# A change to a kernel

A Trainium2 kernel in raw Bass for eight cores. Each change is traced through the code before it is run; then its result is given, and at the end why.

## The inputs

From the reference program:

~~~python
kernel_name = 'mk_xattn_ffn_d2_seqx_r8_2c94a7'
~~~

The reference program's inputs, by name, type and shape, before any split over the cores:

~~~text
x: float32 [32, 128, 128]
ctx_1024: float32 [32, 128, 128]
L0_xattn_Wq: float32 [128, 128]
L0_xattn_bq: float32 [128]
L0_xattn_Wk: float32 [128, 128]
L0_xattn_bk: float32 [128]
L0_xattn_Wv: float32 [128, 128]
L0_xattn_bv: float32 [128]
L0_xattn_Wo: float32 [128, 128]
L0_xattn_bo: float32 [128]
L0_ffn_clip_x: float32 [1]
L0_ffn_clip_down: float32 [1]
L0_ffn_w_gate: float32 [352, 128]
L0_ffn_w_up: float32 [352, 128]
L0_ffn_w_down: float32 [128, 352]
L1_xattn_Wq: float32 [128, 128]
L1_xattn_Wk: float32 [128, 128]
L1_xattn_Wv: float32 [128, 128]
L1_xattn_bv: float32 [128]
L1_xattn_Wo: float32 [128, 128]
L1_xattn_bo: float32 [128]
L1_ffn_gate_w: float32 [16, 128]
L1_ffn_expert_bias: float32 [16]
L1_ffn_w1: float32 [16, 128, 128]
L1_ffn_w2: float32 [16, 128, 128]
L1_ffn_w3: float32 [16, 128, 128]
L1_ffn_sw1: float32 [128, 128]
L1_ffn_sw2: float32 [128, 128]
L1_ffn_sw3: float32 [128, 128]
~~~

## The kernel

This version passes the check below. Parts that the changes do not touch are left out, as marked.

~~~python
from contextlib import ExitStack, contextmanager
import concourse.bass as bass
from concourse import mybir
F32 = mybir.dt.float32
F16 = mybir.dt.float16
BF16 = mybir.dt.bfloat16
ALU = mybir.AluOpType
ACT = mybir.ActivationFunctionType
AX = mybir.AxisListType
P = 128
B = 32
S = 128
D = 128
H = 16
DK = D // H
HG = 4
NG = H // HG
CB = 4
CT = CB * S
NC = B // CB
CORES = 8
OWN = NC // CORES
OB = B // CORES
# ... lines 24 to 27 left out
E = 16
TOPK = 4
R = HG * DK
MROW = 3 * R
# ... lines 32 to 37 left out
EPS = 1e-5
# ... lines 39 to 41 left out
BIG = 1e30
LOSCALE = 2048.0
# ... lines 44 to 51 left out
def build(nc, x, ctxT, w, consts, outT):
    ds = bass.ds
    with ExitStack() as top:
        def sb(name, shape, dt=F32):
            return top.enter_context(nc.sbuf_tensor(name, shape, dt))
        def sem(name):
            return top.enter_context(nc.semaphore(name))
        X = sb("X", [P, B, D])
        XOWN = sb("XOWN", [P, OB, D])
        STATS = sb("STATS", [P, 2, B, 6])
        MV0, MV1 = sb("MV0", [P, B, 2]), sb("MV1", [P, B, 2])
        CMX = sb("CMX", [P, NC])
        MEAN = sb("MEAN", [P, OB])
        RSTD = sb("RSTD", [P, OB])
        VAR, NWS = sb("VAR", [P, OB]), sb("NWS", [P, OB])
        CONST = sb("CONST", [P, 3, CB])
        packed = sb("packed", [P, PACKED])
        identf = packed[:, 0:P]
# ... lines 70 to 78 left out
        onesf = sb("onesf", [P, P])
# ... lines 80 to 82 left out
        HL = sb("HL", [P, 2, 4, CT], F16)
# ... lines 84 to 89 left out
        HOWN = sb("HOWN", [P, NI, CT])
        EXPERTS = E + 1
        n_w = EXPERTS * D
        w_hi, w_lo = (sb(f"experts_{part}", [P, 3 * n_w], F16) for part in ("hi", "lo"))
        SEL = sb("SEL", [P, E, P], F16)
        GW = sb("GW", [P, E])
        EB = sb("EB", [P, E])
        sel_col = sb("sel_col", [P, E])
        PS = top.enter_context(nc.psum_tensor("PS", [P, 8 * 512], F32))
        bank = [PS[:, n * 512:(n + 1) * 512] for n in range(8)]
        def chunk_root(dve, moments, b, step):
            nc.vector.tensor_copy(MEAN[:, :], moments[:, b:b + CB, 0])
            nc.vector.tensor_scalar(VAR[:, :], moments[:, b:b + CB, 1], EPS, None, ALU.add).then_inc(step, 1)
            dve.wait_ge(step, 2)
            nc.vector.tensor_tensor(NWS[:, :], RSTD[:, :], RSTD[:, :], ALU.mult).then_inc(step, 1)
            dve.wait_ge(step, 3)
            nc.vector.scalar_tensor_tensor(NWS[:, :], NWS[:, :], -0.5, VAR[:, :], ALU.mult, ALU.mult).then_inc(step, 1)
# ... lines 107 to 112 stand in the diff
        q_hi, q_lo, k_hi, k_lo = range(4)
        RING_V = 3
        V_SLOT1 = NC % RING_V
        def k_stores(scratch, u):
            rows = scratch.rearrange("(m n d) t -> m d n t", n=3, d=DK)
            return [(rows[:, :, n, :], HL[:, u, part, :]) for n, part in ((0, k_hi), (2, k_hi), (1, k_lo))]
        def q_stores(scratch, u):
            rows = scratch.rearrange("(m n d) t -> m d n t", n=3, d=DK)
            return [(rows[:, :, n, :], HL[:, u, part, :]) for n, part in ((0, q_hi), (1, q_hi), (2, q_lo))]
        def k_loads(scratch, u):
            return [(KP[u][0:MROW, :, :], scratch.rearrange("(g r) t -> r g t", g=NG))]
        def q_loads(scratch, u):
            rows = scratch.rearrange("(g h r) t -> h r g t", g=NG, h=HG)
            step = MROW // HG
            return [(QD[u][step * h:step * (h + 1), :, h, :], rows[h]) for h in range(HG)]
        K_PIECE, V_PIECE, XT_PIECE, Q_PIECE = range(4)
# ... lines 129 to 135 stand in the diff
            nb = B if first else OB
            chunks = nb // CB
            TL = 3 if first else OB
            if first:
                PIECES = [(4 * c + p - (5 if c else 9), c, p) for c in range(chunks) for p in range(4)]
                PIECES += [(4 * chunks + p - 5, chunks, p) for p in (K_PIECE, V_PIECE)]
            else:
                PIECES = []
            order = {(c, p): n for n, (_, c, p) in enumerate(PIECES)}
# ... lines 145 to 154 left out
            LAST = nb + TL + 3
# ... lines 156 to 167 left out
            with ExitStack() as own:
                def osb(name, shape, dt=F32):
                    return own.enter_context(nc.sbuf_tensor(f"{name}{L}", shape, dt))
                XN = osb("XN", [P, 2, CB, D])
# ... lines 172 to 211 left out
                with nc.Block() as block:
# ... lines 213 to 290 left out
                    def _(pool):
                        count = [0]
                        def link(ins):
                            count[0] += 1
                            ins.then_inc(pstep, 1)
                            pool.wait_ge(pstep, count[0])
                        def normalise(which, moments, aggregated, c, out, done):
                            b = slice(c * CB, (c + 1) * CB)
                            full = [P, CB, D]
                            var, mean = moments[:, b, 1], moments[:, b, 0]
                            v, r = NWT[:, which, 0, :], NWT[:, which, 1, :]
                            pool.wait_ge(aggregated, (c + 1) * CB)
                            link(nc.gpsimd.tensor_tensor(v, var, CONST[:, 0, :], ALU.add))
                            link(nc.gpsimd.tensor_tensor(r, v, CONST[:, 1, :], ALU.pow))
                            link(nc.gpsimd.tensor_tensor(v, v, r, ALU.mult))
                            link(nc.gpsimd.tensor_tensor(v, v, r, ALU.mult))
                            link(nc.gpsimd.tensor_tensor(v, v, CONST[:, 1, :], ALU.mult))
                            link(nc.gpsimd.tensor_tensor(v, v, CONST[:, 2, :], ALU.add))
                            link(nc.gpsimd.tensor_tensor(r, r, v, ALU.mult))
                            link(nc.gpsimd.tensor_tensor(out, X[:, b, :], mean.unsqueeze(2).to_broadcast(full), ALU.subtract))
                            nc.gpsimd.tensor_tensor(out, out, r.unsqueeze(2).to_broadcast(full), ALU.mult).then_inc(done, 1)
# ... lines 312 to 325 left out
                        def split_weights(n):
                            a, b = (("w1", "sw1"), ("w3", "sw3"), ("w2", "sw2"))[n]
                            hi, lo = (part[:, n * n_w:(n + 1) * n_w] for part in (w_hi, w_lo))
# ... lines 329 to 332 left out
                        def load_weights(n):
# ... lines 334 to 336 left out
                            raw = w_raw[:, :].rearrange("p (e i) -> p e i", i=D)
                            pool.dma_start(raw[:, 0:E, :], w[a]).then_inc(w_in, 16)
                            pool.dma_start(raw[:, E, :], w[b]).then_inc(w_in, 16)
                        if first:
# ... lines 341 to 354 left out
                                    if s == 7 + 8 * n:
                                        split_weights(n)
                            own_power(pool, last_root)
# ... lines 358 to 363 stand in the diff
                            n = order[c, p]
                            u = q_slot(c)
                            out = piece_bank(c, p)
                            if not first or n >= 4 and (c, p) != (1, V_PIECE):
                                wait(pe, kept, n)
                                wait(pe, low, sum(order[cp] < n for cp in LOWS))
                            if first and (c, p) == (1, V_PIECE):
                                pe.wait_ge(kept, order[0, XT_PIECE] + 1)
# ... lines 372 to 375 left out
                            weights = 1 if not first or c == chunks else 0
# ... lines 377 to 387 left out
                        def scores(b, half):
                            c = b // CB
                            u, tok = q_slot(c), slice(b % CB * S, (b % CB + 1) * S)
                            at = max_bank(b, half)
# ... lines 392 to 486 left out
                        for s in range(START, LAST):
# ... lines 488 to 490 left out
                            if first and 0 <= s < TL:
                                warm(WARM_FILL)
                            if not first and alive(s):
                                warm(WARM_STEP)
                            if alive(t_):
# ... lines 496 to 501 stand in the diff
                                turn_maxima(s - 1)
                            if alive(o):
                                product_v(o)
# ... lines 505 to 514 left out
                            if first and s == LAST - 1:
                                pe.wait_ge(maxed, 2 * nb)
# ... lines 517 to 521 left out
                            if alive(t_):
                                scores_T(t_, 3)
                            if alive(o - 1):
# ... lines 525 to 530 stand in the diff
                            u = q_slot(c)
                            weights = 1 if not first or c == chunks else 0
                            act.wait_ge(piece_mm, order[c, p] + 1)
                            src = piece_bank(c, p)
                            if p == XT_PIECE:
                                ins = nc.scalar.copy(XNT[:, u, :], src)
                            if p in (K_PIECE, Q_PIECE):
                                part, bias = (k_hi, 1) if p == K_PIECE else (q_hi, 0)
                                if first and c >= 2:
                                    if p == K_PIECE:
                                        act.wait_ge(stored_k[u], 48 * (c // 2))
                                        act.wait_ge(spread, c - 1)
# ... lines 543 to 617 left out
                    def _(dve):
# ... lines 619 to 625 left out
                        def make_low(c, p):
                            weights = 1 if not first or c == chunks else 0
                            u = q_slot(c)
                            part, bias = (k_hi, 1) if p == K_PIECE else (q_hi, 0)
                            dve.wait_ge(kept, order[c, p] + 1)
                            nc.vector.scalar_tensor_tensor(HL[:, u, part + 1, :], piece_bank(c, p), bqk[:, weights, bias:bias + 1],
                                                           HL[:, u, part, :], ALU.add, ALU.subtract).then_inc(low, 1)
# ... lines 633 to 641 left out
                        def normalise(b):
                            dve.wait_ge(turned, b + 1)
                            wait(dve, of_turned, b - 1)
                            out = bank[6][:, 0:2 * S].rearrange("p (h v) -> p h v", v=HV)
                            nc.vector.reciprocal(REC[:, b % 2, :].unsqueeze(2), out[:, :, DK:DK + 1]).then_inc(recd, 1)
                            dve.wait_ge(recd, b + 1)
                            nc.vector.tensor_tensor(OQ[:, b % 2, :].rearrange("p (h d) -> p h d", d=DK), out[:, :, 0:DK],
                                                    REC[:, b % 2, :].unsqueeze(2).to_broadcast([P, H, DK]),
                                                    ALU.mult).then_inc(normed, 1)
# ... lines 651 to 690 left out
                        for s in range(START, LAST):
# ... lines 692 to 694 left out
                            if s == (START + OB if first else nb):
                                wait(dve, maxed, 0 if first else 2 * nb)
                                nc.vector.memset(bank[4][:, 0:2 * S], 0.0).then_inc(otz, 1)
# ... lines 698 to 709 left out
                            for b in stats_step.get(s, []):
                                moments_in(b)
                                if b == OB - 1:
                                    dve.wait_ge(agg0, OB)
# ... lines 714 to 719 stand in the diff
                            for c, p in at_step.get(s, []):
                                if (c, p) in low_order:
                                    make_low(c, p)
# ... lines 723 to 728 left out
                        if first:
# ... lines 730 to 735 left out
                            dve.wait_ge(agg1, nb)
# ... lines 737 to 761 left out
        ones_set, padded, made = sem("ones_set"), sem("short_tiles_padded"), sem("bias_operands_made")
# ... lines 763 to 777 left out
        def prepare_vector(dve):
            nc.vector.memset(CONST[:, 0, :], EPS)
            nc.vector.memset(CONST[:, 1, :], -0.5)
            nc.vector.memset(CONST[:, 2, :], 1.5)
            nc.vector.memset(onesf[:, :], 1.0).then_inc(const_made, 1)
            nc.vector.memset(WR[ROWS[-1]:P, NI - 1:2 * NI:NI, :], 0.0).then_inc(padded, 1)
        def prepare_biases(dve):
            dve.wait_ge(packed_in, 16 * len(packed_loads))
# ... lines 786 to 794 stand in the diff
                ins = nc.vector.tensor_scalar(BVW[:, L, :], identf, 0.0, bvc[:, L:L + 1], ALU.mult, ALU.add)
            ins.then_inc(made, 1)
        def prepare_pool(pool, root):
# ... lines 798 to 805 left out
            pool.wait_ge(root, 2)
            nc.gpsimd.memset(KP[1][MROW:MROW + 1, :, :], MSCALE).then_inc(rows_set[1], 1)
            pool.wait_ge(rows_set[1], 1)
        def ffn_weights_vector(dve):
            count = [0]
            def link(ins):
                count[0] += 1
                ins.then_inc(chain, 1)
# ... lines 814 to 835 left out
            def round_down():
                link(nc.vector.tensor_scalar(WDR[:, :], WDR[:, :], ISW[:, 2 * NI:], MAGIC, ALU.mult, ALU.add))
            def clip_tiles():
                linked()
                nc.vector.tensor_scalar(WR[:, :, :], WR[:, :, :], MAGIC, QMAX, ALU.subtract, ALU.min).then_inc(quantised, 1)
            def clip_down():
                nc.vector.tensor_scalar(WDR[:, :], WDR[:, :], MAGIC, QMAX, ALU.subtract, ALU.min).then_inc(quantised, 1)
# ... lines 843 to 856 stand in the diff
                link(nc.vector.tensor_scalar(SIG[:, :], SIG[:, :], 1.0, None, ALU.add))
            def sigmoid():
                linked()
                link(nc.vector.reciprocal(SIG[:, :], SIG[:, :]))
            return [largest, largest_down, scales, inverses, round_tiles(0), round_tiles(1), round_down, clip_tiles,
                    clip_down, diagonal, select_columns, select(0), select(1), sigmoid_sum, sigmoid]
        def ffn_weights_tensor(pe):
# ... lines 864 to 871 left out
            nc.tensor.matmul(bank[5][:, D:2 * D], onesf[:, :], sd_diag[:, :], start=True, stop=True).then_inc(w_turned, 1)
# ... lines 873 to 879 left out
        def ffn():
            LAST_TILE = NI - 1
            TURN, MUL = 1, 2
            RING = 4
            up_bank = bank[2:2 + RING]
            with ExitStack() as own:
                def osb(name, shape, dt=F32):
                    return own.enter_context(nc.sbuf_tensor(name, shape, dt))
# ... lines 888 to 901 left out
                turned, xq = sem("x_turned"), sem("x_integers")
                gate_mm, up_mm, silu = sem("gate_mm"), sem("up_mm"), sem("silu_done")
# ... lines 904 to 927 left out
                with nc.Block() as block:
# ... lines 929 to 931 left out
                        def link(ins):
                            count[0] += 1
                            ins.then_inc(step, 1)
                            dve.wait_ge(step, count[0])
# ... lines 936 to 1047 left out
                        def gate_up(*which):
                            def stage(n):
                                for i in which:
                                    m, rows = n * NI + i, ROWS[i]
                                    if i == 0:
                                        pe.wait_ge(xq, n + 1)
                                    if m >= 2:
                                        pe.wait_ge(silu, m - 1)
                                    nc.tensor.matmul(bank[m % 2][0:rows, :], WGT[:, 0, P * i:P * i + rows], XQ[:, n % 2, :],
                                                     start=True, stop=True).then_inc(gate_mm, 1)
                                    up_read(pe, m - RING)
                                    nc.tensor.matmul(up_bank[m % RING][0:rows, :], WGT[:, 1, P * i:P * i + rows],
                                                     XQ[:, n % 2, :], start=True, stop=True).then_inc(up_mm, 1)
                            return stage
# ... lines 1062 to 1077 left out
                    def _(act):
                        def round_input(n):
                            if n >= 2:
                                act.wait_ge(turned, n - 1)
                            xn = XOWN[:, :, :] if n < OWN else X[:, n * CB:(n + 1) * CB, :]
# ... lines 1083 to 1088 left out
                        def gate_silu(*which):
                            def stage(n):
                                for i in which:
                                    m, rows = n * NI + i, ROWS[i]
                                    act.wait_ge(gate_mm, m + 1)
# ... lines 1094 to 1096 left out
                                    if i == LAST_TILE:
                                        act.wait_ge(up_mm, m + 1)
                                        product_done(act, m - 2 * NI)
                                        nc.scalar.copy(UL[0:rows, n % 2, :], up_bank[m % RING][0:rows, :]).then_inc(up_kept, 1)
# ... lines 1101 to 1108 left out
                        nc.scalar.activation(HQ[:, 1, :], HOWN[:, 1, :], ACT.Copy, bias=-MAGIC).then_inc(h_ints, 1)
        W1, W3, W2 = ([part[:, n * n_w:(n + 1) * n_w].rearrange("p (e i) -> p e i", i=D) for part in (w_hi, w_lo)]
                      for n in range(3))
        def moe():
# ... lines 1113 to 1137 stand in the diff
                HH, HL = (osb(n, [P, SLOTS, TOK], F16) for n in ("HH", "HLE"))
                YT = osb("YT", [P, TOK])
                xn, turned, x_kept, x_hi, x_lo = (sem(f"m_{n}") for n in ("normed", "turned", "xt_kept", "x_hi", "x_lo"))
                logits, chain, ex = sem("m_logits"), sem("router_chain"), sem("router_exp")
# ... lines 1142 to 1217 stand in the diff
                            down_mm(j)
                    @block.scalar
                    def _(act):
                        def make_silu(j):
                            act.wait_ge(gate_mm, j + 1)
                            if j >= 2:
# ... lines 1224 to 1259 stand in the diff
                            make_low(nc.gpsimd, j).then_inc(hid_lo, 1)
                    @block.vector
                    def _(dve):
                        count = [0]
                        def link(ins):
                            count[0] += 1
                            ins.then_inc(chain, 1)
                            dve.wait_ge(chain, count[0])
                        def make_product(j):
                            dve.wait_ge(up_mm, j + 1)
                            dve.wait_ge(silu, j + 1)
                            if j >= RING:
                                dve.wait_ge(hid, j - RING + 1)
                            nc.vector.tensor_tensor(HU[:, j % RING, :], bank[2 + j % 2][:, :], SL[:, j % 2, :],
                                                    ALU.mult).then_inc(product, 1)
                        def gate(j):
# ... lines 1276 to 1301 stand in the diff
                        link(nc.vector.memset(T8[:, :, TOPK:], -BIG))
# ... lines 1303 to 1341 stand in the diff
        ffn()
        layer(1)
        moe()
def kernel(**inputs):
# ... lines 1346 to 1351 left out
    hidden = i[:, None] <= i[None, :]
    hidden[0, 0] = False
# ... lines 1354 to 1373 left out
    for core in range(CORES):
# ... lines 1375 to 1382 left out
    outT = nc.dram_tensor("outT", (D, OB * S), F32, kind="ExternalOutput").ap()
# ... lines 1384 to 1388 left out
~~~

## The check

Each version is built for the chip and then run in the instruction-level simulator with its race detector on. The run must end, and the outputs must be finite and agree with the reference within bounds. A version can fail by a data race, a semaphore race, a deadlock, NaN or inf, wrong values, a read of memory that it has not written, or a refusal by the build. The simulator fills memory that was never written with NaN and refuses most reads of bytes that still belong to an earlier tile.

## Change 1, to the kernel above

~~~diff
--- before.py
+++ after.py
@@ -107,6 +107,24 @@
             dve.wait_ge(step, 4)
             nc.vector.scalar_tensor_tensor(RSTD[:, :], NWS[:, :], 1.5, RSTD[:, :], ALU.add, ALU.mult).then_inc(step, 1)
             dve.wait_ge(step, 5)
+        def begin_root(moments, b, batches, step):
+            nc.vector.tensor_copy(MEAN[:, batches], moments[:, b + batches.start:b + batches.stop, 0])
+            nc.vector.tensor_scalar(VAR[:, batches], moments[:, b + batches.start:b + batches.stop, 1], EPS, None,
+                                    ALU.add).then_inc(step, 1)
+        def part_power(pool, batches, step):
+            pool.wait_ge(step, 1)
+            nc.gpsimd.tensor_tensor(RSTD[:, batches], VAR[:, batches], CONST[:, 1, batches], ALU.pow).then_inc(step, 1)
+        def finish_root(dve, batches, step):
+            r, v, n = RSTD[:, batches], VAR[:, batches], NWS[:, batches]
+            dve.wait_ge(step, 2)
+            nc.vector.tensor_tensor(n, r, r, ALU.mult).then_inc(step, 1)
+            dve.wait_ge(step, 3)
+            nc.vector.scalar_tensor_tensor(n, n, -0.5, v, ALU.mult, ALU.mult).then_inc(step, 1)
+            dve.wait_ge(step, 4)
+            nc.vector.scalar_tensor_tensor(r, n, 1.5, r, ALU.add, ALU.mult).then_inc(step, 1)
+            dve.wait_ge(step, 5)
+        EARLY, FINAL = slice(0, OB - 1), slice(OB - 1, OB)
+        early_root, final_root = sem("early_root_moe"), sem("final_root_moe")
         def own_power(pool, step):
             pool.wait_ge(step, 1)
             nc.gpsimd.tensor_tensor(RSTD[:, :], VAR[:, :], CONST[:, 1, :], ALU.pow).then_inc(step, 1)
@@ -129,7 +147,7 @@
         WEIGHTS_FROM = B - 1
         LEAD = 11
         WARM_START, WARM_FILL, WARM_FFN, WARM_DOWN, WARM_L1, WARM_MOE = 10, 3, 5, 7, 9, 5
-        WARM_AFTER_DOWN, WARM_STEP = 11, 1
+        WARM_AFTER_DOWN, WARM_STEP, WARM_TAIL, WARM_HEAD = 11, 1, 2, 2
         def layer(L):
             t = f"L{L}"
             first = L == 0
@@ -358,6 +376,7 @@
                         else:
                             own_power(pool, root)
                             add_bias(0)
+                            part_power(pool, EARLY, early_root)
                     @block.tensor
                     def _(pe):
                         def piece(c, p):
@@ -496,6 +515,8 @@
                                 scores_T(t_, 0)
                             if alive(o - 2):
                                 project_out(o - 2)
+                            if not first and o == nb:
+                                warm(WARM_TAIL, bank[5][:, 0:P])
                             if alive(t_):
                                 scores_T(t_, 1)
                             if alive(s - 1) and not late(s):
@@ -525,6 +546,8 @@
                                 turn_normed(o - 1)
                             if alive(o):
                                 turn_out(o)
+                            if not first and o >= nb - 1:
+                                warm(2 * WARM_TAIL if s == LAST - 1 else WARM_TAIL, bank[5][:, 0:P])
                     @block.scalar
                     def _(act):
                         def keep_piece(c, p):
@@ -714,6 +737,12 @@
                                     normalise_own()
                             if alive(o - 2):
                                 moments_out(o - 2)
+                            if not first and o - 2 == OB - 2:
+                                dve.wait_ge(agg1, OB - 1)
+                                begin_root(MV1, 0, EARLY, early_root)
+                            if not first and o - 2 == OB - 1:
+                                dve.wait_ge(agg1, OB)
+                                begin_root(MV1, 0, FINAL, final_root)
                             for c in range(chunks + 1 if first else 0):
                                 if s == (4 * c - 4 if c > 1 else (-8, TL)[c]):
                                     spread_k(c)
@@ -786,9 +815,9 @@
             for L in range(2):
                 ins = nc.vector.tensor_scalar(BVW[:, L, :], identf, 0.0, bvc[:, L:L + 1], ALU.mult, ALU.add)
             ins.then_inc(made, 1)
-        def warm(matmuls):
+        def warm(matmuls, at=bank[7][:, 3 * P:4 * P]):
             for _ in range(matmuls):
-                nc.tensor.matmul(bank[7][:, 3 * P:4 * P], onesf[:, :], onesf[:, :], start=True, stop=True)
+                nc.tensor.matmul(at, onesf[:, :], onesf[:, :], start=True, stop=True)
         def prepare_biases(dve):
             dve.wait_ge(packed_in, 16 * len(packed_loads))
             for L in range(2):
@@ -843,14 +872,14 @@
             def diagonal():
                 nc.vector.tensor_scalar(sd_diag[:, :], identf, SW[:, 2 * NI:], None, ALU.mult).then_inc(sd_made, 1)
             def select_columns():
-                link(nc.vector.scalar_tensor_tensor(sel_col[:, :], identf[:, E:2 * E], 1.0 / LOSCALE,
-                                                    identf[:, 0:E], ALU.mult, ALU.add))
+                link(nc.vector.tensor_tensor(sel_col[:, :], identf[:, E:2 * E], identf[:, 0:E], ALU.add))
             def select(part):
                 def stage():
                     if part == 0:
                         linked()
                     e = slice(part * E // 2, (part + 1) * E // 2)
-                    nc.vector.tensor_copy(SEL[:, e, :], sel_col[:, e].unsqueeze(2).to_broadcast([P, E // 2, P]))
+                    nc.vector.tensor_scalar(SEL[:, e, :], sel_col[:, e].unsqueeze(2).to_broadcast([P, E // 2, P]),
+                                            1.0 / LOSCALE, None, ALU.mult)
                 return stage
             def sigmoid_sum():
                 dve.wait_ge(expd, 1)
@@ -1113,25 +1142,33 @@
             TOK = OB * S
             EN = E + 1
             SHARED = E
-            order = [SHARED] + list(range(E))
-            AHEAD = 5
+            AHEAD, LEAD_END = 7, 4
             RING = AHEAD + 2
             SLOTS = 4
-            POOL_LOWS = EN - 2
+            SPREAD_ROWS = 2 * E
+            BY_DVE = (EN - 3, EN - 1)
+            by_pool = [j for j in range(EN) if j not in BY_DVE]
+            PARTS = [slice(0, (OB - 1) * S), slice((OB - 1) * S, TOK)]
+            PART_BATCHES = [range(OB - 1), range(OB - 1, OB)]
+            YHALF = [slice(0, TOK // 2), slice(TOK // 2, TOK)]
+            gate_ups_at, made = [], AHEAD
+            for j in range(EN):
+                upto = min(EN, j + 1 + max(LEAD_END, AHEAD - j // 2))
+                gate_ups_at.append(range(made, max(made, upto)))
+                made = max(made, upto)
             with ExitStack() as own:
                 def osb(name, shape, dt=F32):
                     return own.enter_context(nc.sbuf_tensor(name, shape, dt))
-                XN = osb("XNR", [P, OB, D])
+                XN = XOWN
                 XT = osb("XTR", [P, TOK])
                 XH, XL = osb("XHR", [P, TOK], F16), osb("XLR", [P, TOK], F16)
                 T8 = osb("T8", [P, OB, 8])
-                RAW, ABOVE, EQ, SC = (osb(n, [P, OB, E]) for n in ("RAW", "ABOVE", "EQ", "SC"))
+                SC, SI, EX, EQ = (osb(n, [P, OB, E]) for n in ("SC", "SI", "EX", "EQ"))
                 BI, CUT = osb("BI", [P, OB, E + TOPK]), osb("CUT", [P, OB, E + TOPK])
                 CNT = osb("CNT", [P, OB])
-                GH = osb("GH", [P, OB, E], F16)
-                GP = osb("GP", [P, OB, 2 * E])
+                GG = osb("GG", [P, OB, 2 * E], F16)
                 GT = osb("GT", [P, TOK], F16)
-                SG, SD = osb("SG", [P, OB, E]), osb("SD", [P, OB, E])
+                identh = osb("identh", [P, P], F16)
                 SL = osb("SLE", [P, 2, TOK])
                 HU = osb("HU", [P, RING, TOK])
                 HE = osb("HE", [P, SLOTS, TOK])
@@ -1142,76 +1179,102 @@
                 gates, g_turned, g_kept = sem("gates"), sem("gates_turned"), sem("gates_kept")
                 gate_mm, up_mm, spread, down = sem("e_gate_mm"), sem("e_up_mm"), sem("gates_spread"), sem("e_down_mm")
                 silu, product, hid = sem("e_silu"), sem("e_product"), sem("e_hidden")
-                hid_hi, hid_lo, hid_lo_last = sem("e_hidden_hi"), sem("e_hidden_lo"), sem("e_hidden_lo_last")
-                yk, stored = sem("y_kept"), sem("out_stored")
-                root = sem("own_root_moe")
+                hid_hi, hid_lo, hid_lo_dve = sem("e_hidden_hi"), sem("e_hidden_lo"), sem("e_hidden_lo_dve")
+                yk, yk_dve, stored = sem("y_kept"), sem("y_kept_dve"), sem("out_stored")
+                ident_made, padded_gates = sem("half_identity"), sem("gates_padded")
                 full = [P, OB, E]
                 ybank, gbanks, rbank = bank[4], (bank[5], bank[6]), bank[7]
+                idle = bank[3][:, 0:P]
+                xbanks = (bank[7], bank[6])
                 def low_made(eng, j):
-                    if j < POOL_LOWS:
-                        eng.wait_ge(hid_lo, j + 1)
+                    if j in BY_DVE:
+                        eng.wait_ge(hid_lo_dve, BY_DVE.index(j) + 1)
                     else:
-                        eng.wait_ge(hid_lo_last, j + 1 - POOL_LOWS)
+                        eng.wait_ge(hid_lo, by_pool.index(j) + 1)
+                def hidden(j):
+                    return HU[:, j % RING, :] if j == SHARED else HE[:, j % SLOTS, :]
                 def make_low(engine, j):
-                    return engine.tensor_tensor(HL[:, j % SLOTS, :], HE[:, j % SLOTS, :], HH[:, j % SLOTS, :], ALU.subtract)
+                    return engine.tensor_tensor(HL[:, j % SLOTS, :], hidden(j), HH[:, j % SLOTS, :], ALU.subtract)
                 with nc.Block() as block:
                     @block.tensor
                     def _(pe):
+                        def matmul(out, weights, moving, first, last):
+                            return nc.tensor.matmul(out, weights, moving, start=first, stop=last, skip_group_check=True)
                         def split_product(out, weights, e, hi, lo, first, last):
-                            nc.tensor.matmul(out, weights[0][:, e, :], hi, start=first, stop=False, skip_group_check=True)
-                            nc.tensor.matmul(out, weights[0][:, e, :], lo, start=False, stop=False, skip_group_check=True)
-                            return nc.tensor.matmul(out, weights[1][:, e, :], hi, start=False, stop=last,
-                                                    skip_group_check=True)
+                            matmul(out, weights[0][:, e, :], hi, first, False)
+                            matmul(out, weights[0][:, e, :], lo, False, False)
+                            return matmul(out, weights[1][:, e, :], hi, False, last)
                         def gate_up(j):
-                            k, e = j % 2, order[j]
+                            k = j % 2
                             if j >= 2:
                                 pe.wait_ge(silu, j - 1)
-                            split_product(bank[k][:, :], W1, e, XH[:, :], XL[:, :], True, True).then_inc(gate_mm, 1)
+                            split_product(bank[k][:, :], W1, j, XH[:, :], XL[:, :], True, True).then_inc(gate_mm, 1)
                             if j >= 2:
                                 pe.wait_ge(product, j - 1)
-                            split_product(bank[2 + k][:, :], W3, e, XH[:, :], XL[:, :], True, True).then_inc(up_mm, 1)
+                            split_product(bank[2 + k][:, :], W3, j, XH[:, :], XL[:, :], True, True).then_inc(up_mm, 1)
+                        def first_highs():
+                            pe.wait_ge(x_hi, 2)
+                            for k, weights in ((0, W1), (2, W3)):
+                                for part in range(2):
+                                    matmul(bank[k][:, :], weights[part][:, 0, :], XH[:, :], part == 0, False)
+                        def first_lows():
+                            pe.wait_ge(x_lo, 2)
+                            matmul(bank[0][:, :], W1[0][:, 0, :], XL[:, :], False, True).then_inc(gate_mm, 1)
+                            matmul(bank[2][:, :], W3[0][:, 0, :], XL[:, :], False, True).then_inc(up_mm, 1)
+                        def turn_x(part):
+                            for b in PART_BATCHES[part]:
+                                pe.wait_ge(xn, b + 1)
+                                ins = nc.tensor.transpose(xbanks[part][:, b * S:(b + 1) * S], XN[:, b, :], identf)
+                            ins.then_inc(turned, 1)
+                        def route(part):
+                            pe.wait_ge(x_kept, part + 1)
+                            for b in PART_BATCHES[part]:
+                                ins = nc.tensor.matmul(gbanks[0][:, b * E:(b + 1) * E], XT[:, b * S:(b + 1) * S], GW[:, :],
+                                                       start=True, stop=True)
+                            ins.then_inc(logits, 1)
                         def spread_gates(j):
-                            e = order[j]
-                            if e == SHARED:
-                                return
-                            if j == 1:
+                            if j == 0:
                                 pe.wait_ge(g_kept, 1)
-                            if j >= 3:
+                                if SPREAD_ROWS > 2 * E:
+                                    pe.wait_ge(padded_gates, 1)
+                            if j >= 2:
                                 pe.wait_ge(hid, j - 1)
-                            nc.tensor.matmul(gbanks[j % 2][:, :], SEL[:, e, :], GT[:, :],
+                            nc.tensor.matmul(gbanks[j % 2][:, :], SEL[0:SPREAD_ROWS, j, :], GT[0:SPREAD_ROWS, :],
                                              start=True, stop=True).then_inc(spread, 1)
                         def down_mm(j):
                             k = j % SLOTS
                             low_made(pe, j)
-                            ins = split_product(ybank[:, :], W2, order[j], HH[:, k, :], HL[:, k, :], False, j == EN - 1)
-                            ins.then_inc(down, 1)
+                            if j < EN - 1:
+                                split_product(ybank[:, :], W2, j, HH[:, k, :], HL[:, k, :], False, False).then_inc(down, 1)
+                            else:
+                                for half in YHALF:
+                                    split_product(ybank[:, half], W2, j, HH[:, k, half], HL[:, k, half], False,
+                                                  True).then_inc(down, 1)
                         for b in range(OB):
                             nc.tensor.matmul(ybank[:, b * S:(b + 1) * S], X[:, b, :], identf, start=b == 0,
                                              stop=False, skip_group_check=True)
-                        for b in range(OB):
-                            pe.wait_ge(xn, b + 1)
-                            ins = nc.tensor.transpose(rbank[:, b * S:(b + 1) * S], XN[:, b, :], identf)
-                        ins.then_inc(turned, 1)
-                        pe.wait_ge(x_lo, 1)
-                        gate_up(0)
-                        pe.wait_ge(x_kept, 1)
-                        for b in range(OB):
-                            ins = nc.tensor.matmul(gbanks[0][:, b * E:(b + 1) * E], XT[:, b * S:(b + 1) * S], GW[:, :],
-                                                   start=True, stop=True)
-                        ins.then_inc(logits, 1)
+                        warm(WARM_HEAD, idle)
+                        turn_x(0)
+                        warm(WARM_HEAD, idle)
+                        turn_x(1)
+                        warm(WARM_HEAD, idle)
+                        route(0)
+                        first_highs()
+                        route(1)
+                        first_lows()
                         for j in range(1, AHEAD):
                             gate_up(j)
                         pe.wait_ge(gates, 1)
+                        pe.wait_ge(ident_made, 1)
                         for b in range(OB):
-                            ins = nc.tensor.transpose(rbank[0:2 * E, b * S:(b + 1) * S], GP[:, b, :], identf)
+                            ins = nc.tensor.matmul(rbank[0:2 * E, b * S:(b + 1) * S], GG[:, b, :], identh[:, :],
+                                                   start=True, stop=True)
                         ins.then_inc(g_turned, 1)
                         for j in range(EN):
-                            if j + AHEAD < EN:
-                                gate_up(j + AHEAD)
-                            if j < EN - 1:
+                            for n in gate_ups_at[j]:
+                                gate_up(n)
+                            if j != SHARED:
                                 spread_gates(j)
-                            if j == EN - 2:
-                                spread_gates(EN - 1)
                             if j >= 2:
                                 down_mm(j - 2)
                         for j in (EN - 2, EN - 1):
@@ -1224,36 +1287,50 @@
                                 act.wait_ge(product, j - 1)
                             nc.scalar.activation(SL[:, j % 2, :], bank[j % 2][:, :], ACT.Silu).then_inc(silu, 1)
                         def make_hi(j):
-                            act.wait_ge(hid, j + 1)
+                            if j == SHARED:
+                                act.wait_ge(product, j + 1)
+                            else:
+                                act.wait_ge(hid, j + 1)
                             if j >= SLOTS:
                                 act.wait_ge(down, j - SLOTS + 1)
-                            nc.scalar.copy(HH[:, j % SLOTS, :], HE[:, j % SLOTS, :]).then_inc(hid_hi, 1)
+                            nc.scalar.copy(HH[:, j % SLOTS, :], hidden(j)).then_inc(hid_hi, 1)
                         nc.scalar.activation(YT[:, 0:1], onesf[:, 0:1], ACT.Silu)
-                        act.wait_ge(turned, 1)
-                        nc.scalar.copy(XH[:, :], rbank[:, :]).then_inc(x_hi, 1)
-                        act.wait_ge(x_lo, 1)
-                        nc.scalar.copy(XT[:, :], rbank[:, :]).then_inc(x_kept, 1)
-                        for j in range(3):
+                        for n, part in enumerate(PARTS):
+                            act.wait_ge(turned, n + 1)
+                            nc.scalar.copy(XH[:, part], xbanks[n][:, part]).then_inc(x_hi, 1)
+                        for n, part in enumerate(PARTS):
+                            act.wait_ge(x_lo, n + 1)
+                            nc.scalar.copy(XT[:, part], xbanks[n][:, part]).then_inc(x_kept, 1)
+                        for j in range(2):
                             make_silu(j)
                         act.wait_ge(ex, 1)
-                        nc.scalar.activation(EQ[:, :, :], SC[:, :, :], ACT.Silu).then_inc(ex, 1)
-                        for j in range(3, AHEAD):
+                        nc.scalar.activation(SI[:, :, :], SC[:, :, :], ACT.Silu).then_inc(ex, 1)
+                        for j in range(2, AHEAD):
                             make_silu(j)
                         act.wait_ge(g_turned, 1)
                         nc.scalar.copy(GT[0:2 * E, :], rbank[0:2 * E, :]).then_inc(g_kept, 1)
                         for j in range(EN):
-                            if j + AHEAD < EN:
-                                make_silu(j + AHEAD)
+                            for n in gate_ups_at[j]:
+                                make_silu(n)
                             make_hi(j)
                         act.wait_ge(down, EN)
-                        nc.scalar.copy(YT[:, :], ybank[:, :]).then_inc(yk, 1)
+                        nc.scalar.copy(YT[:, YHALF[0]], ybank[:, YHALF[0]]).then_inc(yk, 1)
                         act.wait_ge(yk, 1)
-                        act.dma_start(outT, YT[:, :]).then_inc(stored, 16)
-                        act.wait_ge(stored, 16)
+                        act.dma_start(outT[:, YHALF[0]], YT[:, YHALF[0]]).then_inc(stored, 16)
+                        act.wait_ge(stored, 32)
+                    @block.sync
+                    def _(sp):
+                        sp.wait_ge(yk_dve, 1)
+                        sp.dma_start(outT[:, YHALF[1]], YT[:, YHALF[1]]).then_inc(stored, 16)
+                        sp.wait_ge(stored, 32)
                     @block.gpsimd
                     def _(pool):
-                        own_power(pool, root)
-                        for j in range(POOL_LOWS):
+                        part_power(pool, FINAL, final_root)
+                        nc.gpsimd.tensor_copy(identh[:, :], identf).then_inc(ident_made, 1)
+                        if SPREAD_ROWS > 2 * E:
+                            pool.wait_ge(ident_made, 1)
+                            nc.gpsimd.memset(GT[2 * E:, :], 0.0).then_inc(padded_gates, 1)
+                        for j in by_pool:
                             pool.wait_ge(hid_hi, j + 1)
                             if j >= SLOTS:
                                 pool.wait_ge(down, j - SLOTS + 1)
@@ -1276,26 +1353,31 @@
                             dve.wait_ge(product, j + 1)
                             if j >= SLOTS:
                                 low_made(dve, j - SLOTS)
-                            if order[j] == SHARED:
-                                ins = nc.vector.tensor_copy(HE[:, j % SLOTS, :], HU[:, j % RING, :])
-                            else:
-                                dve.wait_ge(spread, j)
-                                ins = nc.vector.tensor_tensor(HE[:, j % SLOTS, :], HU[:, j % RING, :],
-                                                              gbanks[j % 2][:, :], ALU.mult)
-                            ins.then_inc(hid, 1)
-                        nc.vector.memset(GT[:, :], 0.0)
+                            dve.wait_ge(spread, j + 1)
+                            nc.vector.tensor_tensor(HE[:, j % SLOTS, :], HU[:, j % RING, :], gbanks[j % 2][:, :],
+                                                    ALU.mult).then_inc(hid, 1)
+                        def low_here(j):
+                            dve.wait_ge(hid_hi, j + 1)
+                            dve.wait_ge(down, j - SLOTS + 1)
+                            make_low(nc.vector, j).then_inc(hid_lo_dve, 1)
+                        def normalise(batches):
+                            for b in batches:
+                                nc.vector.tensor_scalar(XN[:, b, :], X[:, b, :], MEAN[:, b:b + 1], RSTD[:, b:b + 1],
+                                                        ALU.subtract, ALU.mult).then_inc(xn, 1)
+                        def x_low(n):
+                            dve.wait_ge(x_hi, n + 1)
+                            nc.vector.tensor_tensor(XL[:, PARTS[n]], xbanks[n][:, PARTS[n]], XH[:, PARTS[n]],
+                                                    ALU.subtract).then_inc(x_lo, 1)
                         nc.vector.memset(BI[:, :, E:], -BIG)
-                        chunk_root(dve, MV1, 0, root)
-                        for b in range(OB):
-                            nc.vector.tensor_scalar(XN[:, b, :], X[:, b, :], MEAN[:, b:b + 1], RSTD[:, b:b + 1],
-                                                    ALU.subtract, ALU.mult).then_inc(xn, 1)
-                        dve.wait_ge(x_hi, 1)
-                        nc.vector.tensor_tensor(XL[:, :], rbank[:, :], XH[:, :], ALU.subtract).then_inc(x_lo, 1)
-                        make_product(0)
-                        dve.wait_ge(logits, 1)
-                        nc.vector.tensor_copy(RAW[:, :, :], gbanks[0][:, 0:OB * E])
-                        link(nc.vector.tensor_tensor(BI[:, :, 0:E], gbanks[0][:, 0:OB * E].rearrange("p (b e) -> p b e", b=OB),
-                                                     EB[:, :].unsqueeze(1).to_broadcast(full), ALU.add))
+                        finish_root(dve, EARLY, early_root)
+                        normalise(PART_BATCHES[0])
+                        finish_root(dve, FINAL, final_root)
+                        normalise(PART_BATCHES[1])
+                        x_low(0)
+                        x_low(1)
+                        dve.wait_ge(logits, 2)
+                        raw = gbanks[0][:, 0:OB * E].rearrange("p (b e) -> p b e", b=OB)
+                        link(nc.vector.tensor_tensor(BI[:, :, 0:E], raw, EB[:, :].unsqueeze(1).to_broadcast(full), ALU.add))
                         for b in range(OB):
                             ins = nc.vector.max(T8[:, b, :], BI[:, b, 0:E])
                         link(ins)
@@ -1303,39 +1385,33 @@
                         for b in range(OB):
                             ins = nc.vector.match_replace(CUT[:, b, :], T8[:, b, :], BI[:, b, :], BIG)
                         link(ins)
-                        link(nc.vector.tensor_tensor(ABOVE[:, :, :], CUT[:, :, 0:E], BI[:, :, 0:E], ALU.is_equal))
-                        link(nc.vector.scalar_tensor_tensor(SC[:, :, :], ABOVE[:, :, :], -BIG, RAW[:, :, :],
-                                                            ALU.mult, ALU.add))
+                        make_product(0)
+                        link(nc.vector.scalar_tensor_tensor(SC[:, :, :], CUT[:, :, 0:E], -BIG, raw, ALU.add, ALU.add))
                         link(nc.vector.tensor_reduce(CNT[:, :], SC[:, :, :], AX.X, ALU.max))
                         nc.vector.scalar_tensor_tensor(SC[:, :, :], SC[:, :, :], -1.0, CNT[:, :].unsqueeze(2).to_broadcast(full),
                                                        ALU.add, ALU.subtract).then_inc(ex, 1)
                         make_product(1)
-                        dve.wait_ge(ex, 1)
-                        link(nc.vector.reciprocal(SG[:, :, :], SC[:, :, :]))
+                        dve.wait_ge(ex, 2)
+                        link(nc.vector.tensor_tensor(EX[:, :, :], SC[:, :, :], SI[:, :, :], ALU.subtract))
+                        link(nc.vector.reciprocal(EX[:, :, :], EX[:, :, :]))
+                        link(nc.vector.tensor_tensor(EX[:, :, :], SI[:, :, :], EX[:, :, :], ALU.mult))
+                        link(nc.vector.tensor_reduce(CNT[:, :], EX[:, :, :], AX.X, ALU.add))
+                        link(nc.vector.reciprocal(CNT[:, :], CNT[:, :]))
                         make_product(2)
-                        dve.wait_ge(ex, 2)
-                        link(nc.vector.tensor_tensor(SG[:, :, :], EQ[:, :, :], SG[:, :, :], ALU.mult))
-                        link(nc.vector.tensor_scalar(SD[:, :, :], SG[:, :, :], -1.0, 1.0, ALU.mult, ALU.add))
-                        link(nc.vector.reciprocal(SD[:, :, :], SD[:, :, :]))
-                        link(nc.vector.tensor_tensor(EQ[:, :, :], SG[:, :, :], SD[:, :, :], ALU.mult))
-                        link(nc.vector.tensor_reduce(CNT[:, :], EQ[:, :, :], AX.X, ALU.add))
-                        link(nc.vector.reciprocal(CNT[:, :], CNT[:, :]))
-                        link(nc.vector.tensor_tensor(EQ[:, :, :], EQ[:, :, :], CNT[:, :].unsqueeze(2).to_broadcast(full),
-                                                     ALU.mult))
-                        link(nc.vector.tensor_copy(GH[:, :, :], EQ[:, :, :]))
-                        nc.vector.tensor_copy(GP[:, :, 0:E], GH[:, :, :])
-                        link(nc.vector.tensor_tensor(GP[:, :, E:], EQ[:, :, :], GH[:, :, :], ALU.subtract))
-                        nc.vector.tensor_scalar(GP[:, :, E:], GP[:, :, E:], LOSCALE, None, ALU.mult).then_inc(gates, 1)
+                        link(nc.vector.scalar_tensor_tensor(EQ[:, :, :], EX[:, :, :], LOSCALE,
+                                                            CNT[:, :].unsqueeze(2).to_broadcast(full), ALU.mult, ALU.mult))
+                        link(nc.vector.tensor_copy(GG[:, :, 0:E], EQ[:, :, :]))
+                        nc.vector.tensor_tensor(GG[:, :, E:], EQ[:, :, :], GG[:, :, 0:E], ALU.subtract).then_inc(gates, 1)
                         for j in range(3, AHEAD):
                             make_product(j)
-                        for j in range(EN):
+                        for j in range(EN - 1):
                             gate(j)
-                            if j + AHEAD < EN:
-                                make_product(j + AHEAD)
-                        for j in range(POOL_LOWS, EN):
-                            dve.wait_ge(hid_hi, j + 1)
-                            dve.wait_ge(down, j - SLOTS + 1)
-                            make_low(nc.vector, j).then_inc(hid_lo_last, 1)
+                            for n in gate_ups_at[j]:
+                                make_product(n)
+                        for j in BY_DVE:
+                            low_here(j)
+                        dve.wait_ge(down, EN + 1)
+                        nc.vector.tensor_copy(YT[:, YHALF[1]], ybank[:, YHALF[1]]).then_inc(yk_dve, 1)
         k_scratch, q_scratch = ([nc.dram_tensor(f"{n}_scratch{u}", [3 * D, CT], F16, kind="Internal").ap()
                                  for u in range(2)] for n in "kq")
         layer(0)
~~~

### Trace

1. Hunks in order.
 - `begin_root`, `part_power`, `finish_root`: MEAN, VAR, RSTD, NWS by batch slice; semaphores `early_root`, `final_root`.
 - Pool tail of layer 1: `part_power(pool, EARLY, early_root)`.
 - Layer 1 tail: `warm` into `bank[5][:, 0:P]`; `warm` gains `at`.
 - DVE in layer 1: two `begin_root` calls behind `agg1`.
 - `SEL` gets 1/2048 in every selected row.
 - `moe`: the shared expert moves last, AHEAD=7, RING=9, and BY_DVE=(14,16). XN aliases XOWN, x is transposed in parts over banks 7 and 6, router arithmetic is rewritten, and gates are turned by an fp16 matmul.
 - Output: bank 4 finished in two halves, evacuated by ACT and DVE, two output DMAs.

2. Root chain. `begin_root` raises `early_root` to 1, the Pool power to 2, and `finish_root` waits 2, 3, 4, 5 with one increment before each. FINAL does the same on its own semaphore, with its Pool part in the `moe` block. Does Pool write RSTD while DVE still reads the layer's own roots? Pool waits for `early_root` 1, raised by a DVE instruction queued after those reads, and VectorE is strict FIFO. MEAN's copy precedes the incrementing VAR instruction. The creation of `agg1` is left out, so whether it restarts per layer is not printed.

3. Layer-tail `warm` in bank 5. Who else uses bank 5 there is in left-out lines, so nothing is concluded from it.

4. x path. Normalise raises `xn` to 3, then 4. PE turns batches 0..2 into bank 7 (`turned` 1) and batch 3 into bank 6 columns 384:512 (`turned` 2). ACT reads bank 7 after `turned` 1 while PE writes bank 6, so the banks differ. DVE `x_low(0)` waits `x_hi` 1, and ACT's XT copy of part 0 waits `x_lo` 1, so ACT and DVE take bank 7 in turn. Part 1 has the same order in bank 6. XOWN as XN: residuals come from `X[:, b, :]`, and the block boundary separates earlier XOWN users.

5. PE lead. `route(0)` needs `x_kept` 1, which needs `x_lo` 1, which needs `x_hi` 1; all sit behind transposes already issued. `first_highs` starts groups in banks 0 and 2, and `first_lows` ends them. Warm writes to bank 3 precede `gate_up(1)`, which opens bank 3 with `first=True`. `gate_up(5)` needs `product` 4, that is `make_product(3)`, queued after `gates` on DVE. DVE reaches it through `ex` 2, which ACT raises before `make_silu(2)`. No cycle.

6. Router values. For a selected expert CUT is BIG, and `(CUT - BIG) + raw` gives raw, since the stored value and the immediate are the same fp32. An unselected one gives about -1e30. With z = SC and s = silu(z), s/(z - s) equals sigmoid/(1 - sigmoid), which is exp(z). Unselected: s is 0, the reciprocal is about -1e-30, and the product is 0. CNT is at least exp(-1). EQ is the gate times 2048, at most 2048, so it fits fp16, and the low half is its remainder. SEL holds 2^-11 at rows e and E+e, exact in fp16. The spread therefore returns the gate.

7. New names. GG columns 0:E are linked before the subtraction reads them. `identh` is written by Pool from SBUF and guarded by `ident_made`. SPREAD_ROWS is 32, so the branches with `padded_gates` are not built; `GT[0:32]` is written by ACT before `g_kept`, so the removed memset of GT loses no reader. Bank 7 takes the turned gates after `gates`, after every x read. Bank 6 takes spread 1 after `g_kept`, which follows the XT copies on ACT.

8. Expert schedule. `gate_ups_at`: j=0 gives 7, j=1 gives 8, j=2 none, j=3 gives 9, j=5 gives 10, j=7..12 give 11..16, then none; each of 7..16 occurs once. First trip: PE `gate_up(7)` needs `silu` 6 and `product` 6, both made in the lead; spread(0) then frees `gate(0)`. Middle trip, j=3: `gate_up(9)` needs `silu` 8 and `product` 8, made by DVE after gate(0); `make_product(9)` reuses HU slot 0 after `hid` 1. Trip 12: `gate_up(16)` needs `product` 15, made at DVE trip 10.

9. Last trips. `down_mm(14)` needs `hid_lo_dve` 1; `low_here(14)` needs `hid_hi` 15 and `down` 11, already available. Pool's low 15 is its 15th, matching `by_pool.index(15) + 1`. `make_hi(16)` reads HU slot 7 after `product` 17 and needs `down` 13, reached by `down_mm(12)`. `low_here(16)` then gives `hid_lo_dve` 2. No deadlock.

10. Output. `down` reaches 16 after j=15. For j=16 the code runs `for half in YHALF`: three matmuls to `ybank[:, 0:256]` raise it to 17, three to `ybank[:, 256:512]` raise it to 18. `act.wait_ge(down, EN)` is a wait for 17, then ACT reads `ybank[:, YHALF[0]]`. Is PE still writing that bank then? `ybank` is `bank[4]`, 512 fp32 columns, so both halves are one 2 KiB bank on all 128 partitions. The second half's matmuls follow at once, and no wait makes PE pause for ACT's copy.

11. Disjoint columns do not help: the Trainium skill's PSUM page says any two of TensorE write, ScalarE and VectorE access collide on one bank and quadrant even at disjoint columns. It raises an error, and colliding readers mostly get wrong data. Do the two evacuations order themselves? DVE waits `down` 18 (`EN + 1`) and reads columns 256:512 of bank 4 with no wait on `yk`, so it may also overlap ACT's read. The old code waited for the whole sum and had one reader. In step 4, by contrast, the parts sit in different banks and the readers take turns.

12. DMA ends: `stored` collects two increments of 16 and both issuers wait for 32, so neither wait can be met by one transfer alone. `yk` and `yk_dve` each precede their own store.

13. Weighing. Router, rings, roots and semaphore counts close on printed lines. The unordered accesses to bank 4 remain: ACT's read at `down` 17 against PE's second-half writes, then ACT's read against DVE's. PE's next matmuls are already queued when the 17th increment lands, so overlap is to be expected. A race report on that PSUM bank is the forecast; the remaining doubt is whether the detector judges by bank or by bytes.

Verdict before the run: it fails with a data race (chance of passing: 33 in 100).

### Result

The version failed with a data race.

~~~text
PsumBankConflict: PSUM bank conflict (core 0): Activation READ(PS) and the earlier PE WRITE(PS) both use PSUM bank 4, partitions 0-31, and nothing orders them: the earlier instruction is PE instruction #1547 and engine Activation is only synchronized with PE instructions through #1544.
Prior Instruction I-5271 :  PE Matmult out=[dt.float32@PS_set+2304:[[4096, 128], [1, 256]]] in=[dt.float16@HH_set+256:[[2048, 128], [1, 256]], dt.float16@experts_lo_set+6400:[[6528, 128], [1, 128]]] start_tensor_calc=False stop_tensor_calc=True tile_size=(128, 128) tile_position=(0, 0)  update:S[e_down_mm]++1
Current Instruction I-5384 : ACT TensorCopy wait:S[e_down_mm]>=17 out=[dt.float32@YT_set:[[512, 128], [1, 256]]] in=[dt.float32@PS_set+2048:[[4096, 128], [1, 256]]]  update:S[y_kept]++1
~~~

## Trying a fix

Steps 10 and 11 found it: ACT's copy waits `e_down_mm` >= 17, ordering it through PE #1544, while #1547 ends the second half at offset 2304 in bank 4. ACT must wait for 18. Step 11's DVE read must follow `yk`; both halves then keep their engines and stores.

~~~diff
--- before.py
+++ after.py
@@ -1314,5 +1314,5 @@
                                 make_silu(n)
                             make_hi(j)
-                        act.wait_ge(down, EN)
+                        act.wait_ge(down, EN + 1)
                         nc.scalar.copy(YT[:, YHALF[0]], ybank[:, YHALF[0]]).then_inc(yk, 1)
                         act.wait_ge(yk, 1)
@@ -1412,4 +1412,5 @@
                             low_here(j)
                         dve.wait_ge(down, EN + 1)
+                        dve.wait_ge(yk, 1)
                         nc.vector.tensor_copy(YT[:, YHALF[1]], ybank[:, YHALF[1]]).then_inc(yk_dve, 1)
         k_scratch, q_scratch = ([nc.dram_tensor(f"{n}_scratch{u}", [3 * D, CT], F16, kind="Internal").ap()
~~~

Count 18 arrives with PE's last write to bank 4, so ACT reads after all of them, and `yk` is raised when that read completes, so DVE reads next. The count is reachable: 16 plus two halves. ACT's copy needs nothing from DVE after that point, so no cycle forms. The remaining risk is a fault that the stop hid, in the split stores or the rewritten router values; both closed on the printed lines. Chance of passing: 87 in 100.

The patched version passed the check.

The run confirms that ACT's wait for 18 removes the reported conflict and that no other fault shows up; the patched version was not run on a chip. The patch cures the fault and keeps both copies and both stores. `dve.wait_ge(yk, 1)` was not tested alone. Given up is the overlap of ACT's copy with the second half's matmuls and with DVE's copy. Accumulating one half in a separate bank is another place to mend, which no run here tried.

## Why change 1 failed

The deciding rule is on the Trainium skill's PSUM page and in the message: two engines must be ordered by bank and quadrant, not by address. Before the change, one increment covered the whole last product and ACT was the sole reader of the finished sum. A run on a chip would be harmed if the accesses overlap: the same page reports a collision error and mostly wrong data for the reader. The failing kernel was not run on a chip.

The trace in hindsight. Step 10 decided it by deriving the two counts and putting both halves in one bank; step 11 gave the rule. The recount of `gate_ups_at`, the ring slots and the semaphore values in steps 8 and 9 holds.

The doubt in step 13, "whether the detector judges by bank or by bytes", is settled: the reported columns are disjoint and the pair was still refused. The second fault in step 11, ACT's read against DVE's read, was not the pair reported; the patched version orders that pair too, and no run had the first wait mended without the second. Step 3 on bank 5 and the `agg1` remark in step 2 rested on left-out lines; the patched version leaves the printed lines there alone and passes the check.

To carry over. When a PSUM result is finished and evacuated in column halves so that engines can overlap, check whether the halves share a bank. If they do, each reader needs to be ordered against every other engine's access to that bank and quadrant, not only to the columns it reads.
